# A change to a kernel

A Trainium2 kernel in raw Bass. Each change is traced through the code before it is run; then its result is given, and at the end why.

## The inputs

From the reference program:

~~~python
kernel_name = 'mk_flamingo_gated_d2_seqx_r4_fdd3f1'
~~~

The reference program's inputs, by name, type and shape:

~~~text
x: float32 [32, 128, 256]
ctx_1024: float32 [32, 128, 256]
mask_BxS2_ik0: int32 [32, 128]
g_xattn: float32 [2]
g_ffn: float32 [2]
L0_xattn_Wq: float32 [256, 256]
L0_xattn_bq: float32 [256]
L0_xattn_Wk: float32 [256, 256]
L0_xattn_bk: float32 [256]
L0_xattn_Wv: float32 [256, 256]
L0_xattn_bv: float32 [256]
L0_xattn_Wo: float32 [256, 256]
L0_xattn_bo: float32 [256]
L0_ffn_Wr: float32 [256, 8]
L0_ffn_br: float32 [8]
L0_ffn_W_up: float32 [4, 256, 682]
L0_ffn_b_up: float32 [4, 682]
L0_ffn_W_down: float32 [8, 682, 256]
L0_ffn_b_down: float32 [8, 256]
L1_xattn_w_sim: float32 [768]
L1_xattn_b_sim: float32 [1]
L1_xattn_W_qv: float32 [1024, 256]
L1_xattn_b_qv: float32 [256]
L1_ffn_wg: float32 [256, 8]
L1_ffn_W: float32 [8, 256, 256]
L1_ffn_b: float32 [8, 256]
~~~

## The kernel

This version passes the check below. Parts that the changes do not touch are left out, as marked.

~~~python
import numpy as np
import concourse.bass as bass
from concourse import mybir
from contextlib import ExitStack
F32 = mybir.dt.float32
BF16 = mybir.dt.bfloat16
I32 = mybir.dt.int32
ALU = mybir.AluOpType
ACT = mybir.ActivationFunctionType
AX = mybir.AxisListType
REDUCE_MAX = bass.bass_isa.ReduceOp.max
P = 128
BATCHES, SEQ, D = 32, 128, 256
# ... lines 14 to 17 left out
HALVES = D // P
# ... lines 19 to 39 left out
def setup(nc, S, T):
    with ExitStack() as ctx:
# ... lines 42 to 62 left out
        def _(pool):
            nc.gpsimd.memset(S["zero"][:], 0.0).then_inc(zeroed, 1)
            nc.gpsimd.memset(S["ident"][:], 0.0).then_inc(made, 1)
# ... lines 66 to 69 left out
            for m in (S["ident"], S["ident_b"]):
# ... lines 71 to 73 left out
        def _(dve):
            dve.wait_ge(loaded, 48)
            nc.vector.tensor_scalar(mask_add[:], mask_i[:], 0.0, MASKED, ALU.is_equal, ALU.mult).then_inc(masked, 1)
# ... lines 77 to 80 left out
def project_qkv(nc, S, T):
    with ExitStack() as ctx:
        sb = lambda n, s, d=F32: ctx.enter_context(nc.sbuf_tensor(n, s, d))
        sem = ctx.enter_context(Semaphores(nc)).new
        ident = S["ident"]
# ... lines 86 to 148 left out
        def _(pool):
            with pool.Fori(0, QUADS) as q:
                pool.wait_ge(moments_s, q + 1)
                nc.gpsimd.tensor_tensor(vareps[:], moments[:, :, 1], S["eps"][:], ALU.add).then_inc(vareps_s, 1)
# ... lines 153 to 155 left out
        def _(dve):
            def norm(q, par, n16, first):
# ... lines 158 to 168 left out
                for t in range(QUAD):
                    ins = nc.vector.tensor_scalar(xn[par][:, t, :], x_in[par][:, t, :], moments[:, t, 0:1], rstd[:, t:t + 1],
                                                  ALU.subtract, ALU.mult)
                ins.then_inc(xn_s, 1)
            def quad(q, par, first, fresh):
# ... lines 174 to 178 left out
                for h in range(HALVES):
                    dve.wait_ge(hi_s, 4 * q + (h + 1))
                    nc.vector.scalar_tensor_tensor(parts[par][:, 0, h, 1, :], ps_q[h][:], bias_qk[:, 0, h:h + 1],
                                                   parts[par][:, 0, h, 0, :], ALU.add, ALU.subtract).then_inc(lo_s, 1)
                for j in range(2):
# ... lines 184 to 186 left out
                    nc.vector.tensor_tensor(v_out[par][:, 2 * j:2 * j + 2, :], ps_v[j][:].rearrange("p (a d) -> p a d", a=2),
                                            bias_v[:], ALU.add).then_inc(v_s, 1)
                for h in range(HALVES):
                    dve.wait_ge(hi_s, 4 * q + (h + 3))
                    nc.vector.scalar_tensor_tensor(parts[par][:, 1, h, 1, :], ps_k[h][:], bias_qk[:, 1, h:h + 1],
                                                   parts[par][:, 1, h, 0, :], ALU.add, ALU.subtract).then_inc(lo_s, 1)
# ... lines 193 to 209 left out
        def _(act):
            def quad(q, par, first):
                for h in range(HALVES):
# ... lines 213 to 215 left out
                    nc.scalar.activation(xT[par][:, h, :], ps_x[h][:], ACT.Copy).then_inc(xt_s, 1)
# ... lines 217 to 233 left out
        def _(pe):
            def quad(q, par, n16, first):
# ... lines 236 to 238 left out
                for h in range(HALVES):
                    for t in range(QUAD):
                        ins = nc.tensor.transpose(ps_x[h][:, t * P:(t + 1) * P], xn[par][:, t, h * P:(h + 1) * P], ident[:])
# ... lines 242 to 245 left out
                for h in range(HALVES):
                    for t in range(QUAD):
                        ins = nc.tensor.transpose(ps_c[h][:, t * P:(t + 1) * P], c_in[par][:, t, h * P:(h + 1) * P], ident[:])
# ... lines 249 to 281 left out
    def plus(self, d):
        return Step(self.base, self.k + d)
    def count(self, per, extra):
        return self.base * (4 * per) + (self.k * per + extra)
    def dma(self, slots, per=1):
        return self.base * (4 // slots * 16 * per) + 16 * per * (self.k // slots + 1)
    def exists(self):
        return not isinstance(self.base, int) or 0 <= self.base * 4 + self.k < TILES
    def tile(self):
        return self.base * 4 + self.k
def wait(engine, semaphore, value):
    if not isinstance(value, int) or value > 0:
        engine.wait_ge(semaphore, value)
# ... lines 295 to 302 left out
def attention(nc, S, T):
    with ExitStack() as ctx:
        sb = lambda n, s, d=F32: ctx.enter_context(nc.sbuf_tensor(n, s, d))
        sem = ctx.enter_context(Semaphores(nc)).new
        ident, ident_b = S["ident"], S["ident_b"]
# ... lines 308 to 329 left out
        ps = [ctx.enter_context(nc.psum_tensor(f"pb{i}", [P, 512], F32)) for i in range(6)]
# ... lines 331 to 356 left out
        def _(sp):
# ... lines 358 to 362 left out
            def load_stacks(s):
                slot = s.k // 2 % 2
                wait(sp, st_ps, s.count(4, -8))
# ... lines 366 to 375 left out
            def load_tiles(s):
                slot = s.k % 2
                wait(sp, vw_s, s.count(1, -1))
                sp.dma_start(v_in[slot][:], v_t[:, bass.ds(s.tile(), 1), :].rearrange("p a d -> p (a d)")).then_inc(v_in_s[slot], 16)
                wait(sp, x1_s, s.count(1, -1))
# ... lines 381 to 401 left out
        def _(pool):
# ... lines 403 to 406 left out
            nc.gpsimd.tensor_scalar(bo[:], bo[:], S["tanh_g"][:, 0:1], None, ALU.mult).then_inc(thbo_s, 1)
# ... lines 408 to 412 left out
            def widen(s):
                slot = s.k % 2
                pool.wait_ge(v_in_s[slot], s.dma(2))
                wait(pool, ctx_ps, s.count(1, -1))
                nc.gpsimd.tensor_tensor(v_wide[slot][:, :, 0:HD], v_in[slot][:].rearrange("p (h d) -> p h d", h=HEADS),
                                        S["zero"][:, 0:D].rearrange("p (h d) -> p h d", h=HEADS), ALU.add).then_inc(vw_s, 1)
            def emit(s):
                if s.plus(1).exists():
                    widen(s.plus(1))
                if s.exists():
                    slot = s.k % 2
                    pool.wait_ge(x_in_s[slot], s.dma(2))
                    nc.gpsimd.tensor_tensor(x_res[slot][:], x_res[slot][:], bo[:], ALU.add).then_inc(xb_s, 1)
                if s.plus(-1).exists():
                    pool.wait_ge(mom_s, s.count(1, 0))
                    nc.gpsimd.tensor_tensor(vareps[:], moments[(s.k - 1) % 2][:, 1:2], S["eps"][:, 0:1], ALU.add).then_inc(ve_s, 1)
                    pool.wait_ge(ve_s, s.count(1, 0))
                    wait(pool, xn_s, s.count(1, -1))
# ... lines 431 to 434 left out
        def _(dve):
            def row_max(s, g):
                dve.wait_ge(s_ps, s.count(4, g + 1))
                wait(dve, nm_s, s.count(1, 0))
                nc.vector.tensor_reduce(neg_max[:, 4 * g:4 * g + 4], ps_s[g % 2][:].rearrange("p (h k) -> p h k", h=4),
                                        AX.X, ALU.max, negate=True).then_inc(max_s, 1)
            def split_max(s):
                dve.wait_ge(max_s, s.count(4, 4))
                wait(dve, nmT_ps, s.count(1, 0))
# ... lines 444 to 446 left out
            def max_out(s):
                dve.wait_ge(nmT_ps, s.count(1, 1))
                wait(dve, st_ps, s.count(4, 0))
                nc.vector.tensor_copy(nmT[:], ps_nmT).then_inc(nmT_s, 1)
            def normalise(s):
                heads = ps_ctxT[:].rearrange("p (h c) -> p h c", h=HEADS)
                dve.wait_ge(ctxT_ps, s.count(1, 1))
                nc.vector.reciprocal(inv_sum[:], heads[:, :, HD]).then_inc(inv_s, 1)
                dve.wait_ge(inv_s, s.count(1, 1))
                wait(dve, aT_ps, s.count(1, 0))
                nc.vector.tensor_tensor(attn[:].rearrange("p (h d) -> p h d", h=HEADS), heads[:, :, 0:HD],
                                        inv_sum[:].unsqueeze(2).broadcast_to([P, HEADS, HD]), ALU.mult).then_inc(attn_s, 1)
            def residual(s):
# ... lines 460 to 464 left out
                nc.vector.scalar_tensor_tensor(x1[slot][:], ps_o, S["tanh_g"][:, 0:1], x_res[slot][:],
                                               ALU.mult, ALU.add).then_inc(x1_s, 1)
# ... lines 467 to 470 left out
            def norm(s):
                slot = s.k % 2
                dve.wait_ge(rstd_s, s.count(1, 1))
                wait(dve, xnT_ps, s.count(1, -1))
                if s.plus(-2).exists():
                    dve.wait_ge(xn_out[slot], s.plus(-2).dma(2))
                nc.vector.tensor_scalar(xn[slot][:], x1[slot][:], moments[slot][:, 0:1], rstd[:],
                                        ALU.subtract, ALU.mult).then_inc(xn_s, 1)
# ... lines 479 to 501 left out
        def _(act):
            act.wait_ge(w_s, 64)
            def emit(s):
                if s.plus(-1).exists():
                    act.wait_ge(ctx_ps, s.count(1, 0))
                    wait(act, ctxT_ps, s.count(1, -1))
                    nc.scalar.activation(ctxT[:], ps_ctx[:], ACT.Copy).then_inc(ctxT_s, 1)
                if s.exists():
                    for g in range(4):
                        act.wait_ge(st_ps, s.count(4, g + 1))
                        if g < 2:
                            wait(act, ctx_ps, s.count(1, 0))
# ... lines 514 to 517 left out
                if s.plus(-2).exists():
                    act.wait_ge(xnT_ps, s.count(1, -1))
                    wait(act, lg_ps, s.count(1, -2))
                    nc.scalar.activation(xnT[:], ps_xnT.rearrange("p (h t) -> p h t", h=HALVES), ACT.Copy).then_inc(xnT_s, 1)
                if s.plus(-1).exists():
                    act.wait_ge(aT_ps, s.count(1, 0))
                    wait(act, o_ps, s.count(1, -1))
                    nc.scalar.activation(attnT[:], ps_aT.rearrange("p (h t) -> p h t", h=HALVES), ACT.Copy).then_inc(aT_s, 1)
# ... lines 526 to 531 left out
        def _(pe):
# ... lines 533 to 536 left out
            def scores(s, g):
# ... lines 538 to 540 left out
                wait(pe, max_s, s.count(4, g - 1))
# ... lines 542 to 545 left out
            def shifted(s, g):
                if g == 0:
                    pe.wait_ge(nmT_s, s.count(1, 1))
                wait(pe, exp_s, s.count(4, g - 1))
# ... lines 550 to 554 left out
            def context(s, g):
                pe.wait_ge(exp_s, s.count(4, g + 1))
                if g == 0:
                    pe.wait_ge(vw_s, s.count(1, 1))
                    wait(pe, ctxT_s, s.count(1, 0))
# ... lines 560 to 563 left out
            def emit(s):
# ... lines 565 to 580 left out
                if s.plus(-1).exists():
                    pe.wait_ge(ctxT_s, s.count(1, 0))
                    wait(pe, lg_s, s.count(1, -2))
                    for g in range(4):
                        ins = nc.tensor.transpose(ps_ctxT[:, g * P:(g + 1) * P], ctxT[:, g * P:(g + 1) * P], ident[:])
                    ins.then_inc(ctxT_ps, 1)
                if s.plus(-2).exists():
                    pe.wait_ge(xn_s, s.count(1, -1))
                    wait(pe, x1_s, s.count(1, -1))
                    for h in range(HALVES):
                        ins = nc.tensor.transpose(ps_xnT[:, h * P:(h + 1) * P], xn[s.k % 2][:, h * P:(h + 1) * P], ident[:])
# ... lines 592 to 594 left out
                if s.plus(-1).exists():
                    pe.wait_ge(attn_s, s.count(1, 0))
                    wait(pe, nmT_s, min_tile(s.count(1, 1)))
                    for h in range(HALVES):
                        ins = nc.tensor.transpose(ps_aT[:, h * P:(h + 1) * P], attn[:, h * P:(h + 1) * P], ident[:])
# ... lines 600 to 616 left out
            def max_T(s):
                pe.wait_ge(nm_s, s.count(1, 1))
                wait(pe, aT_s, s.count(1, -1))
# ... lines 620 to 631 left out
def route_top_k(nc, S, T):
    E, TT, N = EXPERTS, TOK_T, EXPERTS * TOK_T
    with ExitStack() as ctx:
# ... lines 635 to 647 left out
        count = sb("count", [P, 1], BF16)
# ... lines 649 to 665 left out
        ps = [ctx.enter_context(nc.psum_tensor(f"pc{i}", [P, 512], F32)) for i in range(6)]
        ps_l, ps_k, ps_n, ps_t, ps_c, ps_i = ps
        (lg_s, mx_s, sub_s, ex_s, sum_s, rec_s, sc_s, keyT_s, key_s, iota_s, tab_s, bit_s, thr0_s, cand_s, cnt_s, cntb_s, tot_s,
         step_s, thr_s, row_s, thrT_s, thrb_s, cmp_s, cnt1_s, red_s, scan_s, off_s, rank_s, early_s, mix_s, ch_s, cnt2_s, pos_s,
# ... lines 670 to 686 left out
        def _(pool):
# ... lines 688 to 701 left out
            for e in range(E):
# ... lines 703 to 705 left out
                nc.gpsimd.tensor_tensor(hot_v[e % 2][:, :, 1, :], hot_b[e % 2][:], tile_no[:], ALU.mult).then_inc(hott_s, 1)
        @block.scalar
        def _(act):
# ... lines 709 to 711 left out
            nc.scalar.activation(keys[:], ps_k[:, 0:2 * P], ACT.Copy).then_inc(key_s, 1)
        @block.vector
        def _(dve):
# ... lines 715 to 727 left out
            V.tensor_reduce(tmax[:], lg, AX.X, ALU.max).then_inc(mx_s, 1)
# ... lines 729 to 731 left out
            V.tensor_reduce(tsum[:], ex[:], AX.X, ALU.add).then_inc(sum_s, 1)
            dve.wait_ge(sum_s, 1)
            V.reciprocal(tsum[:], tsum[:]).then_inc(rec_s, 1)
            dve.wait_ge(rec_s, 1)
            V.tensor_tensor(score[:], ex[:], tsum[:].unsqueeze(2).broadcast_to([P, TT, E]), ALU.mult).then_inc(sc_s, 1)
            dve.wait_ge(key_s, 1)
            dve.wait_ge(bit_s, 8)
            with dve.Fori(0, KEY_BITS) as i:
# ... lines 740 to 742 left out
                V.tensor_scalar(junk[:], keys[:], cand[:].bitcast(F32), None, ALU.is_ge, ALU.add,
                                accum_out=count_f[:]).then_inc(cnt_s, 1)
# ... lines 745 to 747 left out
                V.tensor_scalar(step[:], ps_n[:, 0:1], CAP - 0.5, bit_f[:, bit], ALU.is_ge, ALU.mult).then_inc(step_s, 1)
# ... lines 749 to 751 left out
            V.tensor_copy(thr_row[:], thr[0:E, :].bitcast(F32).broadcast_to([E, P])).then_inc(row_s, 1)
# ... lines 753 to 758 left out
            def ranks(ps_c, done):
                tot = ps_c[:, N:]
                V.tensor_tensor_scan(scan[:].rearrange("p e t -> p (e t)"), S["keep"][:].rearrange("p e t -> p (e t)"), tot, 0.0,
                                     ALU.mult, ALU.add).then_inc(scan_s, 1)
# ... lines 763 to 765 left out
                V.tensor_tensor(rank[:], scan[:], ps_c[:, 0:N].rearrange("p (e t) -> p e t", e=E), ALU.add).then_inc(rank_s, 1)
# ... lines 767 to 769 left out
            V.tensor_reduce(n_above[:], ps_t[:, N:2 * N].rearrange("p (e t) -> p e t", e=E), AX.X, ALU.add).then_inc(red_s, 1)
            ranks(ps_c, 0)
            dve.wait_ge(red_s, 1)
            V.tensor_tensor(rank[:], rank[:], n_above[:].unsqueeze(2).broadcast_to([P, E, TT]), ALU.add).then_inc(early_s, 1)
            dve.wait_ge(early_s, 1)
            V.scalar_tensor_tensor(early[:].rearrange("p e t -> p (e t)"), rank[:].rearrange("p e t -> p (e t)"), CAP - 0.5,
                                   equal[:].rearrange("p e t -> p (e t)"), ALU.is_lt, ALU.mult).then_inc(mix_s, 1)
            dve.wait_ge(mix_s, 1)
            V.tensor_tensor(chosen[:], early[:], above[:], ALU.add).then_inc(ch_s, 1)
            dve.wait_ge(cnt2_s, 1)
            ranks(ps_i, 1)
            V.tensor_scalar(rank[:], rank[:], 2.0 * TOKENS, None, ALU.add).then_inc(pos_s, 1)
            dve.wait_ge(pos_s, 1)
            V.scalar_tensor_tensor(pos_i[:].rearrange("p e t -> p (e t)"), chosen[:].rearrange("p e t -> p (e t)"), -2.0 * TOKENS,
                                   rank[:].rearrange("p e t -> p (e t)"), ALU.mult, ALU.add).then_inc(posi_s, 1)
# ... lines 785 to 790 left out
            for e in range(E):
# ... lines 792 to 800 left out
                V.tensor_scalar(hot_v[par][:, :, 0, :], hot_b[par][:], part_no[:], None, ALU.mult).then_inc(hotv_s, 1)
# ... lines 802 to 804 left out
            V.scalar_tensor_tensor(idx_i[:], idx_f[:, :, 1, :], float(P), idx_f[:, :, 0, :], ALU.mult, ALU.add).then_inc(idxi_s, 1)
        @block.tensor
        def _(pe):
            for t in range(TT):
                ins = nc.tensor.transpose(ps_l[:, t * E:(t + 1) * E], S["logitsT"][:, t * P:(t + 1) * P], S["ident"][0:E, 0:E])
            ins.then_inc(lg_s, 1)
            pe.wait_ge(sc_s, 1)
            for j in range(2):
                ins = nc.tensor.transpose(ps_k[:, j * P:(j + 1) * P], score[:, j * SEG:(j + 1) * SEG, :].rearrange("p t e -> p (t e)"),
                                          S["ident"][:])
# ... lines 815 to 819 left out
            pe.wait_ge(row_s, 1)
            nc.tensor.transpose(ps_t[:, 0:E], thr_row[:], S["ident"][0:E, 0:E]).then_inc(thrT_s, 1)
# ... lines 822 to 837 left out
def expert_choice_ffn(nc, S, T):
# ... lines 839 to 842 left out
    with ExitStack() as ctx:
        sb = lambda n, s, d=F32: ctx.enter_context(nc.sbuf_tensor(n, s, d))
        sem = ctx.enter_context(Semaphores(nc)).new
        ident = S["ident"]
# ... lines 847 to 893 left out
        def _(pool):
# ... lines 895 to 902 left out
            def add(e, par):
# ... lines 904 to 906 left out
                for c in range(ST):
                    pool.indirect_dma_start(
                        out=T["resid"], out_offset=bass.IndirectOffsetOnAxis(ap=S["idx"][:, e, c:c + 1], axis=0),
                        in_=y[par][:, c, :], in_offset=None, compute_op=ALU.add).then_inc(added, 16)
            gather(0, 0, True)
            gather(1, 1, True)
            for e in range(EXPERTS):
                add(e, e % 2)
# ... lines 915 to 918 left out
        def _(dve):
            for i in range(2):
                nc.vector.memset(mid[i][MT - 1][:], 1.0).then_inc(one_s, 1)
            def emit(g, first, last):
                for par in range(2):
# ... lines 924 to 929 left out
                    nc.vector.tensor_scalar(gate[par][:], rows[par][:, :, bass.ds(g * 2 + (D + par), 1)].rearrange("p c a -> p (c a)"),
                                            S["tanh_g"][:, 2:3], None, ALU.mult).then_inc(gate_s, 1)
                    dve.wait_ge(gate_s, e + 1)
                    for c in range(ST):
# ... lines 934 to 937 left out
                        nc.vector.tensor_scalar(y[par][:, c, :], ps_y[c // 2][:, c % 2 * D:(c % 2 + 1) * D], gate[par][:, c:c + 1],
                                                None, ALU.mult).then_inc(y_s, 1)
            groups(dve, emit)
        @block.scalar
        def _(act):
            act.wait_ge(one_s, 2)
            def emit(g, first, last):
                for par in range(2):
# ... lines 946 to 949 left out
                    nc.scalar.activation(gT[par][:, 0, :], ps_t[0][:], ACT.Copy).then_inc(gT_s, 1)
# ... lines 951 to 960 left out
        def _(pe):
            def turn(e, par, n16, first):
# ... lines 963 to 965 left out
                for h in range(HALVES):
                    for c in range(ST):
                        ins = nc.tensor.transpose(ps_t[h][:, c * P:(c + 1) * P], rows[par][:, c, h * P:(h + 1) * P], ident[:])
# ... lines 969 to 990 left out
                                               w_dn[par][0:n, m, :], start=(m == 0), stop=(m == MT - 1))
                    if c % 2:
                        ins.then_inc(y_ps, 1)
            def emit(g, first, last):
                for par in range(2):
                    e = g * 2 + par
                    up(g, e, par, first)
                    if not (last and par == 1):
                        turn(e + 1, 1 - par, (g + (1 + par)) * 16 * ST, False)
                    down(g, e, par, first)
            turn(0, 0, 16 * ST, True)
            groups(pe, emit)
ROW1 = D + 4
DROPPED = 2 * TOKENS
def deep_steps(engine, emit, head, tail):
    for k in range(-head, 8):
        emit(Step(0, k))
    with engine.Fori(2, TILES // 4 - 1) as base:
        for k in range(4):
            emit(Step(base, k))
    for k in range(4 + tail):
        emit(Step(TILES // 4 - 1, k))
def bidirectional_attention(nc, S, T):
    E, HEAD, TAIL = EXPERTS, 3, 10
    with ExitStack() as ctx:
        sb = lambda n, s, d=F32: ctx.enter_context(nc.sbuf_tensor(n, s, d))
        four = lambda n, s, d=F32: [sb(f"{n}{i}", s, d) for i in range(4)]
        sem = ctx.enter_context(Semaphores(nc)).new
        ident = S["ident"]
        w_f = sb("w_f", [P, 4, HALVES, D])
        w_sim = sb("w_sim", [P, 3, HALVES])
        w1_row, b_sim = sb("w1_row", [P, D]), sb("b_sim", [P, 1])
        b_qv = sb("b_qv", [P, D])
        wg = sb("wg", [P, HALVES, EXPERTS])
        x_in, c_in, xb = four("dx_in", [P, D]), four("dc_in", [P, D]), four("dxb", [P, D])
        enc = four("enc", [P, D + 1])
        stats, moments = four("d_stats", [P, 6]), four("d_moments", [P, 2])
        vareps, rstd = four("d_vareps", [P, 1]), four("d_rstd", [P, 1])
        stats4, moments4 = four("d_stats4", [P, 6]), four("d_moments4", [P, 2])
        vareps4 = four("d_vareps4", [P, 1])
        encT, encW, hqT, ehqT = (four(n, [P, HALVES, P]) for n in ("encT", "encW", "hqT", "ehqT"))
        cT = four("d_cT", [P, HALVES, P])
        neg_max, row_sum, inv = four("d_neg_max", [P, 1]), four("d_row_sum", [P, 1]), four("d_inv", [P, 1])
# ... lines 1034 to 1040 stand in the diff
        rows = sb("d_rows", [P, TILES, ROW1])
        lgT = sb("r_lgT", [EXPERTS, QUAD, P])
        prob, first = sb("r_prob", [P, QUAD, E]), sb("r_first", [P, QUAD, E])
        rev_i, rev = sb("r_rev_i", [P, QUAD, E], I32), sb("r_rev", [P, QUAD, E])
        base_i, base = sb("r_base_i", [P, QUAD, E], I32), sb("r_base", [P, QUAD, E])
        tok_i = sb("r_tok_i", [P, TILES], I32)
        tmax, tsum, inv_e, pmax, best = (sb("r_" + n, [P, QUAD]) for n in ("tmax", "tsum", "inv", "pmax", "best"))
        chosen = sb("r_chosen", [P, QUAD, E], BF16)
        seen = sb("r_seen", [P, E])
        rank, kept, place = sb("r_rank", [P, QUAD, E]), sb("r_kept", [P, QUAD, E]), sb("r_place", [P, QUAD, E])
        slot = sb("r_slot", [P, QUAD])
        dest = sb("r_dest", [P, QUAD, 1], I32)
        pool_spare, route_spare = sb("r_pool_spare", [P, 1]), sb("r_spare", [P, 1])
        ps = [ctx.enter_context(nc.psum_tensor(f"pe{i}", [P, 512], F32)) for i in range(8)]
        ps_t, ps_sim, ps_route, ps_hq, ps_out, ps_row, ps_col, ps_x4 = ps
        ps_a, ps_lg = ps_sim, ps_x4
        w_s, one_s, thb_s, tab_s = sem("pe_w"), sem("pe_one"), sem("pe_thb"), sem("pe_tab")
        x_in_s, c_in_s = [sem(f"pe_xin{i}") for i in range(4)], [sem(f"pe_cin{i}") for i in range(4)]
        (t_ps, enc_s, encT_s, cT_s, encW_s, sim_ps, max_s, exp_s, inv_s, an_s, a_ps, aT_s, hq_ps, hqT_s, ehqT_s, prod_s, s1_s, v_s,
         vmax_s, vsub_s, vexp_s, row_ps, invb_s, row_s, col_ps, col_s, wc_s, out_ps, x3_s, st_s, mom_s, ve_s, rstd_s, st4_s,
         mom4_s, ve4_s, rstd4_s, xn4_s, x4_ps, x4T_s, lg_ps, lg_s, xb_s, keep_s, stored_s) = (sem("pe_" + n) for n in (
            "t_ps", "enc", "encT", "cT", "encW", "sim_ps", "max", "exp", "inv", "an", "a_ps", "aT", "hq_ps", "hqT", "ehqT",
            "prod", "s1", "v", "vmax", "vsub", "vexp", "row_ps", "invb", "row", "col_ps", "col", "wc", "out_ps", "x3", "st", "mom", "ve",
            "rstd", "st4", "mom4", "ve4", "rstd4", "xn4", "x4_ps", "x4T", "lg_ps", "lg", "xb", "keep", "stored"))
        lt_ps, sub_s, pexp_s, chosen_s, cnt_ps, dest_s, sent_s, free_s, chain = (sem("pr_" + n) for n in (
            "lt_ps", "sub", "exp", "chosen", "cnt_ps", "dest", "sent", "free", "chain"))
        block = ctx.enter_context(nc.Block())
        x_t = T["resid"].rearrange("(t p) d -> p t d", p=P)
        c_t = T["ctx"].rearrange("(t p) d -> p t d", p=P)
        out_t = T["out"].rearrange("(t p) d -> p t d", p=P)
        one = lambda ap: ap.rearrange("p a d -> p (a d)")
        def quad_of(s, k):
            return s.plus(-k)
        def at(u, per, extra):
            return u.base * per + (u.k // 4 * per + extra)
        @block.sync
        def _(sp):
            def load(s):
                slot4 = s.k % 4
                wait(sp, enc_s, s.count(1, -3))
                wait(sp, xb_s, s.count(1, -3))
                sp.dma_start(x_in[slot4][:], one(x_t[:, bass.ds(s.tile(), 1), :])).then_inc(x_in_s[slot4], 16)
                wait(sp, hq_ps, s.count(1, -3))
# ... lines 1084 to 1104 left out
        def _(pool):
# ... lines 1106 to 1111 left out
            def power(u, mom, mom_sem, ve, ve_sem, out, out_sem):
                pool.wait_ge(mom_sem, u.count(1, 1))
                G.tensor_tensor(ve[u.k % 4][:], mom[u.k % 4][:, 1:2], S["eps"][:, 0:1], ALU.add).then_inc(ve_sem, 1)
# ... lines 1115 to 1118 left out
            def emit(s):
# ... lines 1120 to 1125 left out
                if u.exists():
                    pool.wait_ge(enc_s, u.count(1, 1))
                    wait(pool, s1_s, u.count(1, -3))
                    G.tensor_tensor(prod[u.k % 4][:], enc[u.k % 4][:, 0:D], w1_row[:], ALU.mult).then_inc(prod_s, 1)
                if s.exists():
                    pool.wait_ge(v_s, s.count(1, 1))
                    pool.wait_ge(x_in_s[slot4], s.dma(4))
                    wait(pool, x3_s, s.count(1, -3))
                    G.tensor_tensor(xb[slot4][:], x_in[slot4][:], b_qv[:], ALU.add).then_inc(xb_s, 1)
                    G.partition_all_reduce(v_max[slot4][:], v[slot4][:], P, REDUCE_MAX).then_inc(vmax_s, 1)
                u = s.plus(-3)
                if u.exists():
                    power(u, moments4, mom4_s, vareps4, ve4_s, rstd4_out, rstd4_s)
                u = s.plus(3)
                if u.exists():
                    power(u, moments, mom_s, vareps, ve_s, rstd_out, rstd_s)
                for k, sent in ((3, (0,)), (0, (1,)), (1, (2, 3))):
                    u = quad_of(s, 11 + (k + 1) % 4)
                    if s.k % 4 == k and u.exists():
                        pool.wait_ge(dest_s, at(u, 1, 1))
                        for j in sent:
                            pool.indirect_dma_start(out=T["slots"], out_offset=bass.IndirectOffsetOnAxis(ap=dest[:, j, :], axis=0),
                                                    in_=rows[:, u.tile() + j, :], in_offset=None,
                                                    bounds_check=TOKENS - 1, oob_is_err=False).then_inc(sent_s, 16)
            G.memset(pool_spare[:], 0.0).then_inc(free_s, 1)
            pool.wait_ge(w_s, 96)
            G.tensor_scalar(b_qv[:], b_qv[:], S["tanh_g"][:, 1:2], None, ALU.mult).then_inc(thb_s, 1)
            pool.wait_ge(thb_s, 1)
            for tile in range(-HEAD, TILES + TAIL):
                emit(Step(0, tile))
            pool.wait_ge(sent_s, 16 * TILES)
        @block.vector
        def _(dve):
            V = nc.vector
            def statistics(u):
                i = u.k % 4
                dve.wait_ge(x_in_s[i], u.dma(4))
                V.bn_stats(stats[i][:], x_in[i][:]).then_inc(st_s, 1)
                settle(nc, S, dve, st_s, u.count(1, 1))
                V.bn_aggr(moments[i][:], stats[i][:]).then_inc(mom_s, 1)
            def normalise(u):
                i = u.k % 4
                dve.wait_ge(mom_s, u.count(1, 1))
# ... lines 1169 to 1177 stand in the diff
                    V.tensor_scalar(encW[u.k % 4][:, h, :], encT[u.k % 4][:, h, :], w_sim[:, 2, h:h + 1], w_sim[:, 1, h:h + 1],
                                    ALU.mult, ALU.add).then_inc(encW_s, 1)
            def row_max(u):
                i = u.k % 4
                dve.wait_ge(sim_ps, u.count(1, 1))
                V.tensor_reduce(neg_max[i][:], ps_sim[:, 0:P], AX.X, ALU.max, negate=True).then_inc(max_s, 1)
                dve.wait_ge(s1_s, u.count(1, 1))
                dve.wait_ge(max_s, u.count(1, 1))
                V.tensor_scalar(v[i][:], s1[i][:], b_sim[:], neg_max[i][:], ALU.add, ALU.subtract).then_inc(v_s, 1)
            def sub_max(u):
# ... lines 1188 to 1199 stand in the diff
                V.tensor_copy(hc_col[i][:], ps_col[:, 0:HALVES]).then_inc(col_s, 1)
                dve.wait_ge(col_s, u.count(1, 1))
                for h in range(HALVES):
                    V.scalar_tensor_tensor(w_c[i][:, h, :], w_f[:, 3, h, :], hc_col[i][:, h:h + 1], w_f[:, 0, h, :],
                                           ALU.mult, ALU.add).then_inc(wc_s, 1)
            def scale_a(u):
                i = u.k % 4
                dve.wait_ge(exp_s, u.count(1, 1))
                V.reciprocal(inv[i][:], row_sum[i][:]).then_inc(inv_s, 1)
                dve.wait_ge(inv_s, u.count(1, 1))
                V.tensor_scalar(a_n[i][:], a_w[i][:], inv[i][:], None, ALU.mult).then_inc(an_s, 1)
            def product(u):
                i = u.k % 4
                dve.wait_ge(hqT_s, u.count(1, 1))
                V.tensor_tensor(ehqT[i][:], hqT[i][:], encT[i][:], ALU.mult).then_inc(ehqT_s, 1)
            def residual(u):
                i = u.k % 4
                dve.wait_ge(out_ps, u.count(1, 1))
                dve.wait_ge(xb_s, u.count(1, 1))
                wait(dve, keep_s, u.count(1, -3))
                V.scalar_tensor_tensor(row4[i][:, 0:D], ps_out[:, 0:D], S["tanh_g"][:, 1:2], xb[i][:], ALU.mult, ALU.add).then_inc(x3_s, 1)
                dve.wait_ge(x3_s, u.count(1, 1))
                V.bn_stats(stats4[i][:], row4[i][:, 0:D]).then_inc(st4_s, 1)
            def aggregate(u):
                i = u.k % 4
                settle(nc, S, dve, st4_s, u.count(1, 1))
                V.bn_aggr(moments4[i][:], stats4[i][:]).then_inc(mom4_s, 1)
            def normalise4(u):
                i = u.k % 4
                dve.wait_ge(mom4_s, u.count(1, 1))
                dve.wait_ge(rstd4_s, u.count(1, 1))
                V.tensor_copy(row4[i][:, D:D + 1], moments4[i][:, 0:1])
                V.tensor_scalar(xn4[i][:], row4[i][:, 0:D], moments4[i][:, 0:1], row4[i][:, D + 1:D + 2],
                                ALU.subtract, ALU.mult).then_inc(xn4_s, 1)
            LINKS = 13
            over_e = lambda m: m[:].unsqueeze(2).broadcast_to([P, QUAD, E])
            flat = lambda m: m[:].rearrange("p t e -> p (t e)")
            route = lambda i: ps_route[:, i * QUAD * E:(i + 1) * QUAD * E].rearrange("p (t e) -> p t e", e=E)
            def link(u, i, ins):
                ins.then_inc(chain, 1)
                dve.wait_ge(chain, at(u, LINKS, i))
            def route_shift(u):
                dve.wait_ge(lt_ps, at(u, 1, 1))
                link(u, 1, V.tensor_reduce(tmax[:], route(0), AX.X, ALU.max))
                V.tensor_tensor(prob[:], route(0), over_e(tmax), ALU.subtract).then_inc(sub_s, 1)
            def route_choose(u):
                dve.wait_ge(pexp_s, at(u, 1, 1))
                link(u, 2, V.tensor_reduce(tsum[:], prob[:], AX.X, ALU.add))
                link(u, 3, V.reciprocal(inv_e[:], tsum[:]))
                link(u, 4, V.tensor_tensor(prob[:], prob[:], over_e(inv_e), ALU.mult))
                link(u, 5, V.tensor_reduce(pmax[:], prob[:], AX.X, ALU.max))
                link(u, 6, V.tensor_tensor(first[:], prob[:], over_e(pmax), ALU.is_equal))
                link(u, 7, V.tensor_tensor(first[:], first[:], rev[:], ALU.mult))
                link(u, 8, V.tensor_reduce(best[:], first[:], AX.X, ALU.max))
                V.tensor_tensor(chosen[:], first[:], over_e(best), ALU.is_equal).then_inc(chosen_s, 1)
            def route_place(u):
                dve.wait_ge(cnt_ps, at(u, 1, 1))
                link(u, 9, V.tensor_tensor(rank[:], route(1), seen[:].unsqueeze(1).broadcast_to([P, QUAD, E]), ALU.add))
                V.tensor_tensor(seen[:], seen[:], ps_route[:, 2 * QUAD * E:2 * QUAD * E + E], ALU.add)
                V.tensor_tensor(place[:], rank[:], base[:], ALU.add)
                link(u, 10, V.scalar_tensor_tensor(flat(kept), flat(rank), CAP - 0.5, flat(chosen), ALU.is_lt, ALU.mult))
                link(u, 11, V.tensor_tensor(place[:], place[:], kept[:], ALU.mult))
                V.tensor_scalar(rows[:, bass.ds(u.tile(), QUAD), D + 2], pmax[:], S["tanh_g"][:, 3:4], None, ALU.mult)
                link(u, 12, V.tensor_reduce(slot[:], place[:], AX.X, ALU.add))
                dve.wait_ge(free_s, at(u, 1, 1))
                link(u, 13, V.tensor_scalar(dest[:, :, 0], slot[:], float(DROPPED), None, ALU.add))
                dve.wait_ge(keep_s, u.count(1, 4))
                V.memset(route_spare[:], 0.0).then_inc(dest_s, 1)
# ... lines 1268 to 1283 stand in the diff
                    route_shift(quad_of(s, 8))
                if s.k % 4 == 1 and quad_of(s, 9).exists():
                    route_choose(quad_of(s, 9))
                if s.k % 4 == 2 and quad_of(s, 10).exists():
                    route_place(quad_of(s, 10))
                if s.plus(-3).exists():
                    aggregate(s.plus(-3))
                if s.plus(1).exists():
                    weigh(s.plus(1))
                if s.plus(-2).exists():
                    fold(s.plus(-2))
                if now:
                    product(s)
                if s.plus(3).exists():
                    statistics(s.plus(3))
                if s.plus(2).exists():
                    normalise(s.plus(2))
            dve.wait_ge(one_s, 4)
            dve.wait_ge(tab_s, 3)
            V.tensor_copy(rev[:], rev_i[:])
            V.tensor_copy(base[:], base_i[:])
            V.memset(seen[:], 0.0)
            V.tensor_copy(rows[:, :, D + 3], tok_i[:]).then_inc(tab_s, 1)
            dve.wait_ge(tab_s, 4)
            dve.wait_ge(w_s, 96)
            deep_steps(dve, emit, HEAD, TAIL)
        @block.scalar
        def _(act):
            def copy(dst, src, s_):
                nc.scalar.activation(dst, src, ACT.Copy).then_inc(s_, 1)
            def emit(s):
                halves = lambda p: p.rearrange("p (h t) -> p h t", h=HALVES)
                i = s.k % 4
# ... lines 1317 to 1322 stand in the diff
                    act.wait_ge(xn4_s, u4.count(1, 1))
                    copy(one(rows[:, bass.ds(u4.tile(), 1), 0:D + 2]), row4[j][:], keep_s)
                if s.plus(-1).exists():
                    v_i = (s.k - 1) % 4
                    act.wait_ge(vsub_s, s.count(1, 0))
                    nc.scalar.activation(v_exp[v_i][:], v_sub[v_i][:], ACT.Exp).then_inc(vexp_s, 1)
                if s.exists():
                    act.wait_ge(a_ps, s.count(1, 1))
                    copy(aT[i][:], ps_a[:, P:2 * P], aT_s)
                u = s.plus(1)
                if u.exists():
                    act.wait_ge(t_ps, u.count(1, 1))
                    copy(encT[u.k % 4][:], halves(ps_t[:, 0:D]), encT_s)
                    copy(cT[u.k % 4][:], halves(ps_t[:, D:2 * D]), cT_s)
                if u4.exists():
                    act.wait_ge(x4_ps, u4.count(1, 1))
                    copy(x4T[j][:], halves(ps_x4[:, 0:D]), x4T_s)
# ... lines 1340 to 1345 stand in the diff
                    copy(lgT[:, j, :], ps_lg[0:EXPERTS, D:D + P], lg_s)
                u = quad_of(s, 8)
                if s.k % 4 == 0 and u.exists():
                    act.wait_ge(sub_s, at(u, 1, 1))
                    nc.scalar.activation(prob[:], prob[:], ACT.Exp).then_inc(pexp_s, 1)
            deep_steps(act, emit, HEAD, TAIL)
        @block.tensor
        def _(pe):
            M = nc.tensor
            def emit(s):
                i = s.k % 4
                if s.exists():
                    pe.wait_ge(encW_s, s.count(2, 2))
                    pe.wait_ge(cT_s, s.count(1, 1))
                    wait(pe, aT_s, s.count(1, 0))
                    for h in range(HALVES):
                        ins = M.matmul(ps_sim[:, 0:P], encW[i][:, h, :], cT[i][:, h, :], start=(h == 0), stop=(h == HALVES - 1))
                    ins.then_inc(sim_ps, 1)
                u = s.plus(-3)
                if u.exists():
                    pe.wait_ge(ehqT_s, u.count(1, 1))
                    pe.wait_ge(wc_s, u.count(2, 2))
                    wait(pe, x3_s, u.count(1, 0))
                    n, j = 0, u.k % 4
                    for op, w in ((hqT[j], w_f[:, 1]), (ehqT[j], w_f[:, 2]), (encT[j], w_c[j][:])):
                        for h in range(HALVES):
                            ins = M.matmul(ps_out[:, 0:D], op[:, h, :], w[:, h, :], start=(n == 0), stop=(n == 5))
                            n += 1
                    ins.then_inc(out_ps, 1)
                if s.exists():
                    pe.wait_ge(an_s, s.count(1, 1))
                    M.transpose(ps_a[:, P:2 * P], a_n[i][:], ident[:]).then_inc(a_ps, 1)
                u = s.plus(1)
                if u.exists():
                    j = u.k % 4
                    pe.wait_ge(enc_s, u.count(1, 1))
                    pe.wait_ge(c_in_s[j], u.dma(4))
                    wait(pe, cT_s, u.count(1, 0))
                    for h in range(HALVES):
                        M.transpose(ps_t[:, h * P:(h + 1) * P], enc[j][:, h * P:(h + 1) * P], ident[:])
                    for h in range(HALVES):
                        ins = M.transpose(ps_t[:, D + h * P:D + (h + 1) * P], c_in[j][:, h * P:(h + 1) * P], ident[:])
                    ins.then_inc(t_ps, 1)
                u = s.plus(-4)
                if u.exists():
                    pe.wait_ge(xn4_s, u.count(1, 1))
                    wait(pe, lg_s, u.count(1, 0))
                    for h in range(HALVES):
                        ins = M.transpose(ps_x4[:, h * P:(h + 1) * P], xn4[u.k % 4][:, h * P:(h + 1) * P], ident[:])
                    ins.then_inc(x4_ps, 1)
                u = s.plus(-1)
                if u.exists():
                    pe.wait_ge(vexp_s, u.count(1, 1))
                    wait(pe, row_s, u.count(1, 0))
                    M.matmul(ps_row[0:1, 0:D + 1], v_exp[u.k % 4][:], enc[u.k % 4][:], start=True, stop=True).then_inc(row_ps, 1)
# ... lines 1401 to 1409 stand in the diff
                    wait(pe, hqT_s, s.count(1, 0))
                    for h in range(HALVES):
                        ins = M.matmul(ps_hq[:, h * P:(h + 1) * P], c_in[i][:, h * P:(h + 1) * P], aT[i][:], start=True, stop=True)
                    ins.then_inc(hq_ps, 1)
                u = s.plus(-4)
                if u.exists():
                    pe.wait_ge(x4T_s, u.count(1, 1))
                    for h in range(HALVES):
                        ins = M.matmul(ps_lg[0:EXPERTS, D:D + P], wg[:, h, :], x4T[u.k % 4][:, h, :], start=(h == 0), stop=(h == HALVES - 1))
                    ins.then_inc(lg_ps, 1)
                u = quad_of(s, 7)
                if s.k % 4 == 3 and u.exists():
                    pe.wait_ge(lg_s, u.count(1, 4))
                    wait(pe, chain, at(u, 13, -3))
                    M.matmul(ps_route[:, 0:E], lgT[:, 0, :], ident[0:E, 0:E], start=True, stop=True)
                    for t in range(1, QUAD):
                        ins = M.transpose(ps_route[:, t * E:(t + 1) * E], lgT[:, t, :], ident[0:E, 0:E])
                    ins.then_inc(lt_ps, 1)
                u = quad_of(s, 10)
                if s.k % 4 == 2 and u.exists():
                    pe.wait_ge(chosen_s, at(u, 1, 1))
                    C = QUAD * E
                    for t in range(QUAD):
                        M.matmul(ps_route[:, C + t * E:C + (t + 1) * E], S["before"][:], chosen[:, t, :], start=True, stop=(t == 0))
                        for r in range(t):
                            M.matmul(ps_route[:, C + t * E:C + (t + 1) * E], S["ones_b"][:], chosen[:, r, :], start=False, stop=(r == t - 1))
                    for t in range(QUAD):
                        ins = M.matmul(ps_route[:, 2 * C:2 * C + E], S["ones_b"][:], chosen[:, t, :], start=(t == 0), stop=(t == QUAD - 1))
                    ins.then_inc(cnt_ps, 1)
            pe.wait_ge(w_s, 96)
            deep_steps(pe, emit, HEAD, TAIL)
def first_choice_ffn(nc, S, T):
    ST = CAP // P
    with ExitStack() as ctx:
        sb = lambda n, s, d=F32: ctx.enter_context(nc.sbuf_tensor(n, s, d))
        two = lambda n, s, d=F32: [sb(f"{n}{i}", s, d) for i in range(2)]
        sem = ctx.enter_context(Semaphores(nc)).new
        rows, xn, rT = [sb(f"g_rows{i}", [P, ST, ROW1]) for i in range(4)], two("g_xn", [P, ST, D]), two("g_rT", [P, HALVES, CAP])
        w, bias = two("g_w", [P, HALVES, D]), two("g_b", [P, D])
        yb, y, idx = two("g_yb", [P, ST, D]), two("g_y", [P, ST, D]), two("g_idx", [P, ST], I32)
        ps = [ctx.enter_context(nc.psum_tensor(f"pg{i}", [P, 512], F32)) for i in range(8)]
        w_in, sent = ([sem(f"pg_{n}{i}") for i in range(2)] for n in ("w", "sent"))
# ... lines 1452 to 1480 left out
        def _(act):
            def emit(e, par, n16, first, last):
                for h in range(HALVES):
# ... lines 1484 to 1486 left out
                    nc.scalar.activation(rT[par][:, h, :], ps[par * 2 + h][:], ACT.Copy).then_inc(rT_s, 1)
# ... lines 1488 to 1490 left out
        def _(dve):
            def norm(e, par, n16, first):
# ... lines 1493 to 1495 left out
                for c in range(ST):
                    nc.vector.tensor_scalar(xn[par][:, c, :], rows[e % 4][:, c, 0:D], rows[e % 4][:, c, D:D + 1], rows[e % 4][:, c, D + 1:D + 2],
                                            ALU.subtract, ALU.mult).then_inc(xn_s, 1)
            def emit(e, par, n16, first, last):
# ... lines 1500 to 1504 left out
                nc.vector.tensor_scalar(idx[par][:], rows[e % 4][:, :, D + 3], -1.0, float(TOKENS), ALU.mult, ALU.add).then_inc(idx_s, 1)
                dve.wait_ge(w_in[par], n16 * 2)
                for j in range(2):
                    dve.wait_ge(y_ps, e * 2 + (j + 1))
                    nc.vector.tensor_tensor(yb[par][:, 2 * j:2 * j + 2, :], ps[4 + par * 2 + j][:].rearrange("p (c d) -> p c d", c=2),
                                            bias[par][:].unsqueeze(1).broadcast_to([P, 2, D]), ALU.add).then_inc(yb_s, 1)
                    dve.wait_ge(yb_s, e * 2 + (j + 1))
                    for c in (2 * j, 2 * j + 1):
                        nc.vector.scalar_tensor_tensor(y[par][:, c, :], yb[par][:, c, :], rows[e % 4][:, c, D + 2:D + 3],
                                                       rows[e % 4][:, c, 0:D], ALU.mult, ALU.add).then_inc(y_s, 1)
# ... lines 1515 to 1518 left out
        def _(pe):
            def turn(e, par, first):
# ... lines 1521 to 1523 left out
                for h in range(HALVES):
                    for c in range(ST):
                        ins = nc.tensor.transpose(ps[par * 2 + h][:, c * P:(c + 1) * P], xn[par][:, c, h * P:(h + 1) * P], S["ident"][:])
# ... lines 1527 to 1543 left out
def program(nc, T):
    with ExitStack() as ctx:
        def keep(name, shape, dtype=F32):
            return ctx.enter_context(nc.sbuf_tensor("s_" + name, shape, dtype))
        S = {name: keep(name, shape, dtype) for name, shape, dtype in (
            ("ident", [P, P], F32), ("ident_b", [P, P], BF16), ("minus_half", [P, QUAD], F32), ("eps", [P, QUAD], F32), ("spare", [P, 1], F32), ("tanh_g", [P, 4], F32),
# ... lines 1550 to 1592 left out
~~~

## The check

Each version is built for the chip and then run in the instruction-level simulator with its race detector on. The run must end, and the outputs must be finite and agree with the reference within bounds. A version can fail by a data race, a semaphore race, a deadlock, NaN or inf, wrong values, a read of memory that it has not written, or a refusal by the build. The simulator fills memory that was never written with NaN and refuses most reads of bytes that still belong to an earlier tile.

## Change 1, to the kernel above

~~~diff
--- before.py
+++ after.py
@@ -1034,7 +1034,7 @@
         a_w, a_n, aT = four("a_w", [P, P]), four("a_n", [P, P]), four("d_aT", [P, P])
         prod = four("d_prod", [P, D])
         s1, v, v_max, v_sub, v_exp = (four("d_" + n, [P, 1]) for n in ("s1", "v", "vmax", "vsub", "vexp"))
-        inv_b, hc_row, hc_col = four("d_inv_b", [1, 1]), four("d_hc_row", [1, D]), four("d_hc_col", [P, HALVES])
+        inv_b, hc_row, hc_col = four("d_inv_b", [1, 1]), four("d_hc_row", [1, D + 1]), four("d_hc_col", [P, HALVES])
         w_c = four("d_w_c", [P, HALVES, D])
         row4 = four("d_row4", [P, D + 2])
         xn4, x4T = four("d_xn4", [P, D]), four("d_x4T", [P, HALVES, P])
@@ -1169,9 +1169,6 @@
                 dve.wait_ge(rstd_s, u.count(1, 1))
                 V.tensor_scalar(enc[i][:, 0:D], x_in[i][:], moments[i][:, 0:1], rstd[i][:],
                                 ALU.subtract, ALU.mult).then_inc(enc_s, 1)
-            def dot_w1(u):
-                dve.wait_ge(prod_s, u.count(1, 1))
-                V.tensor_reduce(s1[u.k % 4][:], prod[u.k % 4][:], AX.X, ALU.add).then_inc(s1_s, 1)
             def weigh(u):
                 dve.wait_ge(encT_s, u.count(1, 1))
                 for h in range(HALVES):
@@ -1188,12 +1185,10 @@
                 i = u.k % 4
                 dve.wait_ge(vmax_s, u.count(1, 1))
                 V.tensor_tensor(v_sub[i][:], v[i][:], v_max[i][:], ALU.subtract).then_inc(vsub_s, 1)
-            def context_row(u):
+            def context_sum(u):
                 i = u.k % 4
-                dve.wait_ge(row_ps, u.count(1, 1))
-                V.reciprocal(inv_b[i][:], ps_row[0:1, D:D + 1]).then_inc(invb_s, 1)
-                dve.wait_ge(invb_s, u.count(1, 1))
-                V.tensor_scalar(hc_row[i][:], ps_row[0:1, 0:D], inv_b[i][:], None, ALU.mult).then_inc(row_s, 1)
+                dve.wait_ge(row_s, u.count(1, 1))
+                V.reciprocal(inv_b[i][:], hc_row[i][:, D:D + 1]).then_inc(invb_s, 1)
             def fold(u):
                 i = u.k % 4
                 dve.wait_ge(col_ps, u.count(1, 1))
@@ -1268,16 +1263,15 @@
             def emit(s):
                 now = s.exists()
                 if now:
-                    dot_w1(s)
                     row_max(s)
                 if s.plus(-4).exists():
                     normalise4(s.plus(-4))
                 if now:
                     scale_a(s)
+                if s.plus(-2).exists():
+                    context_sum(s.plus(-2))
                 if s.plus(-1).exists():
                     sub_max(s.plus(-1))
-                if s.plus(-2).exists():
-                    context_row(s.plus(-2))
                 if s.plus(-3).exists():
                     residual(s.plus(-3))
                 if s.k % 4 == 0 and quad_of(s, 8).exists():
@@ -1317,6 +1311,8 @@
                 u4 = s.plus(-4)
                 j = u4.k % 4
                 if s.exists():
+                    act.wait_ge(prod_s, s.count(1, 1))
+                    nc.scalar.activation(prod[i][:], prod[i][:], ACT.Copy, accum_out=s1[i][:]).then_inc(s1_s, 1)
                     act.wait_ge(max_s, s.count(1, 1))
                     nc.scalar.activation(a_w[i][:], ps_sim[:, 0:P], ACT.Exp, bias=neg_max[i][:], accum_out=row_sum[i][:]).then_inc(exp_s, 1)
                 if u4.exists():
@@ -1340,6 +1336,10 @@
                 if s.exists():
                     act.wait_ge(hq_ps, s.count(1, 1))
                     copy(hqT[i][:], halves(ps_hq[:, 0:D]), hqT_s)
+                u = s.plus(-1)
+                if u.exists():
+                    act.wait_ge(row_ps, u.count(1, 1))
+                    copy(hc_row[u.k % 4][:], ps_row[0:1, 0:D + 1], row_s)
                 if u4.exists():
                     act.wait_ge(lg_ps, u4.count(1, 1))
                     wait(act, lt_ps, at(u4.plus(-j), 1, 0))
@@ -1401,9 +1401,10 @@
                 u = s.plus(-2)
                 if u.exists():
                     pe.wait_ge(row_s, u.count(1, 1))
+                    pe.wait_ge(invb_s, u.count(1, 1))
                     wait(pe, col_s, u.count(1, 0))
                     for h in range(HALVES):
-                        ins = M.matmul(ps_col[:, h:h + 1], hc_row[u.k % 4][:, h * P:(h + 1) * P], ident[0:1, 0:1], start=True, stop=True)
+                        ins = M.matmul(ps_col[:, h:h + 1], hc_row[u.k % 4][:, h * P:(h + 1) * P], inv_b[u.k % 4][:], start=True, stop=True)
                     ins.then_inc(col_ps, 1)
                 if s.exists():
                     pe.wait_ge(aT_s, s.count(1, 1))
~~~

### Trace

1. The diff, hunk by hunk.
- Hunk 1: `hc_row` grows from `[1, D]` to `[1, D + 1]`, 257 fp32, four slots.
- Hunk 2: VectorE `dot_w1` goes, with its `prod_s` wait, its reduce into `s1` and its `s1_s` increment.
- Hunk 3: `context_row` becomes `context_sum`: waits `row_s`, reciprocal of `hc_row[i][:, D:D + 1]` into `inv_b`, increments `invb_s`. VectorE's `row_ps` and `invb_s` waits, its read of `ps_row` and its `row_s` increment go.
- Hunk 4: `dot_w1(s)` is dropped; `context_sum(s-2)` stands before `sub_max(s-1)`.
- Hunk 5: ScalarE waits `prod_s`, copies `prod` in place with `accum_out=s1[i]`, increments `s1_s`.
- Hunk 6: ScalarE waits `row_ps`, copies `ps_row[0:1, 0:D + 1]` into `hc_row`, increments `row_s`.
- Hunk 7: TensorE also waits `invb_s`; the moving operand becomes `inv_b` instead of `ident[0:1, 0:1]`.

2. Values and legality. The matmul gives `hc_row[k]·inv_b` in `ps_col[:, h]`, the product VectorE formed before. `inv_b` is `[1, 1]` fp32 in SBUF on partition 0, matching the stationary operand's one partition. Column 256 of `hc_row` is written by the 257-wide copy before the reciprocal, through `row_s`. The Trainium skill, "ScalarE activation tables", states that the accumulator output adds the fp32 results along the free dimension, so `s1` is the row sum. The copy reads 257 columns, inside one 512-column bank. Each `hc_row` slot grows by four bytes.

3. Counts. `count(1, 1)` of tile t is t + 1. `s1_s`, `row_s` and `invb_s` each keep one incrementing engine and one increment per tile. Tile 0 waits for 1; at base 2, k 0 (tile 8) `row_max` waits `s1_s` ≥ 9; the last tile waits for TILES. Hunk 6 in tail step TILES serves tile TILES−1. No second source can meet these waits.

4. Deadlock? Engine orders in step s:
- ScalarE: s1(s), exp(s), keep(s−4), vexp(s−1), aT(s), encT/cT(s+1), x4T, hqT(s), row(s−1), lgT.
- VectorE: row_max(s), normalise4, scale_a(s), context_sum(s−2), sub_max(s−1), residual(s−3), …, fold(s−2), product(s).
- TensorE: sim(s), out(s−3), a_ps(s), t_ps(s+1), x4, row_ps(s−1), col(s−2), hq(s), lg.

`row_max` increments `max_s` before it waits `s1_s`, and s1(s) needs only `prod_s`, which VectorE needed at the same place before. `context_sum(s−2)` needs row(s−2) from ScalarE step s−1, which needs `row_ps` and `hq_ps` from TensorE step s−1. col(s−2) needs `invb_s`, raised early in VectorE step s. row_ps(s−1) waits `row_s` ≥ s−1, raised in ScalarE step s−1. Every new edge points backwards or to an earlier place in the step, so no cycle forms.

5. `ps_row` bank. TensorE writes tile u after `wait(pe, row_s, u.count(1, 0))`, the completion of ScalarE's copy of tile u−1. ScalarE reads after `act.wait_ge(row_ps, u.count(1, 1))`. VectorE no longer touches the bank. Both directions are ordered.

6. `prod[i]`. GpSimdE writes it, ScalarE reads and rewrites it after `prod_s`. GpSimdE's next write to the slot, tile u, has `wait(pool, s1_s, u.count(1, -3))`: for u = 4 that is 1, the completion of ScalarE's copy of tile 0. That covers the new in-place write too.

7. `s1[i]` rewritten by ScalarE for tile s while VectorE's `tensor_scalar` of tile s−4 still reads? Before, both sat on VectorE. ScalarE in step s−1 waits `vsub_s` ≥ `count(1, 0)` = s−1, the completion of `sub_max(s−2)`. That instruction waited `vmax_s` ≥ s−1, raised by GpSimdE after `pool.wait_ge(v_s, s.count(1, 1))` for tile s−2, so `v_s` ≥ s−1. The read of tile s−4 is increment s−3. For s = 4: ScalarE step 3 waits `vsub_s` ≥ 3, implying `v_s` ≥ 3 against the needed 1. The chain is made of semaphores throughout, so the overwrite comes later.

8. `hc_row[u%4]` rewritten by ScalarE in step u+1. Earlier readers are the reciprocal and the col matmuls of tile u−4. TensorE issues col(u−4) in step u−2 after `invb_s` ≥ u−3. ScalarE waits `row_ps` ≥ u+1, raised by a matmul in TensorE step u+1. The Trainium skill, "PSUM — Partial Sum Buffer", states that matmuls start and complete in program order, so col(u−4) is finished. A second chain exists: row_ps(u) follows sim and out waits, and out(u−4) in step u−1 waits `wc_s`, which follows `col_ps` through `fold`. Tile 4, slot 0: row_ps(4) in step 5 is issued after out(0) in step 3 waited `wc_s` ≥ 2. Both readers are done.

9. `inv_b[i]`, now read by TensorE. The read follows `pe.wait_ge(invb_s, u.count(1, 1))`. VectorE rewrites the slot for tile u in step u+2; `fold(u−4)` in step u−2 waited `col_ps` ≥ u−3, the last col matmul. The removed `dve.wait_ge(invb_s, …)` guarded only the removed `tensor_scalar`. The write against the older write is covered by `col_ps` following `invb_s`.

10. Removed orderings. `context_row` made VectorE wait `row_ps`; `context_sum` waits `row_s`, which follows `row_ps` of the same tile, so `enc` and `v_exp` reads by row_ps(s−2) remain known to VectorE in step s. `dot_w1` made VectorE wait `prod_s`; `row_max` waits `s1_s`, which follows `prod_s`. So `normalise(s+2)` still rewrites `enc` slot of tile s−2 after its readers. Did ScalarE or TensorE learn anything through VectorE's old `row_s`? It implied `row_max(u+2)` done by col(u); `invb_s` comes from the same step, after `scale_a`. It also implied `sub_max(u+1)`, whose `vsub_s` TensorE already has through `vexp_s` for row_ps(u+1), issued just before col(u). The row_ps(u) wait formerly implied VectorE step u+1 progress; a_ps(u+1) earlier in that step waits `an_s`, and `vexp_s` covers `sub_max(u)`.

11. ScalarE neighbours. s1(s) and exp(s) are consecutive, both with `accum_out`, on disjoint operands (`prod`, `s1` against `ps_sim`, `neg_max`, `a_w`, `row_sum`). Neither reads the other's output. Whether the accumulator restarts per instruction, the Trainium skill does not say for ScalarE; the printed lines pass no accumulated state between them. The row copy shares no memory with hqT or lgT. `w1_row` readiness lies in GpSimdE's `w_s` wait, untouched.

12. Weighing. Counts agree, no cycle forms, and each new access has a semaphore chain. The riskiest ordering is ScalarE's rewrite of `s1[i]` with no direct wait, closed by `act.wait_ge(vsub_s, s.count(1, 0))` in the previous step. The residual risk is a builder check on Copy with `accum_out`. The forecast is a pass.

Verdict before the run: it passes the check (chance of passing: 77 in 100).

### Result

The version passed the check.

## Why change 1 passed

A near version failed with a data race:

~~~text
PsumBankConflict: PSUM bank conflict (core 0): Activation READ(pe5) and the earlier DVE READ(pe5) both use PSUM bank 5, partitions 0-31, and nothing orders them: the earlier instruction is DVE instruction #913 and engine Activation is only synchronized with DVE instructions through #910.
Prior Instruction I-5906 : DVE Reciprocal wait:S[pe_row_ps]>=1 out=[dt.float32@d_inv_b0_set:[[1, 1], [1, 1]]] in=[dt.float32@pe5_set+256:[[512, 1], [1, 1]]]  update:S[pe_invb]++1
Current Instruction I-6804 : ACT Activation wait:S[pe_row_ps]>=1 out=[dt.float32@d_hc_row0_set:[[256, 1], [1, 256]]] in=[dt.float32@pe5_set:[[512, 1], [1, 256]], 0, 1, 0] func=ActivationFunctionType.Copy  update:S[pe_row]++1
~~~

From that version to this one:

~~~diff
--- before.py
+++ after.py
@@ -1035,5 +1035,5 @@
         prod = four("d_prod", [P, D])
         s1, v, v_max, v_sub, v_exp = (four("d_" + n, [P, 1]) for n in ("s1", "v", "vmax", "vsub", "vexp"))
-        inv_b, hc_row, hc_col = four("d_inv_b", [1, 1]), four("d_hc_row", [1, D]), four("d_hc_col", [P, HALVES])
+        inv_b, hc_row, hc_col = four("d_inv_b", [1, 1]), four("d_hc_row", [1, D + 1]), four("d_hc_col", [P, HALVES])
         w_c = four("d_w_c", [P, HALVES, D])
         row4 = four("d_row4", [P, D + 2])
@@ -1188,6 +1188,6 @@
             def context_sum(u):
                 i = u.k % 4
-                dve.wait_ge(row_ps, u.count(1, 1))
-                V.reciprocal(inv_b[i][:], ps_row[0:1, D:D + 1]).then_inc(invb_s, 1)
+                dve.wait_ge(row_s, u.count(1, 1))
+                V.reciprocal(inv_b[i][:], hc_row[i][:, D:D + 1]).then_inc(invb_s, 1)
             def fold(u):
                 i = u.k % 4
@@ -1269,4 +1269,6 @@
                 if now:
                     scale_a(s)
+                if s.plus(-2).exists():
+                    context_sum(s.plus(-2))
                 if s.plus(-1).exists():
                     sub_max(s.plus(-1))
@@ -1285,6 +1287,4 @@
                 if s.plus(-2).exists():
                     fold(s.plus(-2))
-                if s.plus(-1).exists():
-                    context_sum(s.plus(-1))
                 if now:
                     product(s)
@@ -1340,5 +1340,5 @@
                 if u.exists():
                     act.wait_ge(row_ps, u.count(1, 1))
-                    copy(hc_row[u.k % 4][:], ps_row[0:1, 0:D], row_s)
+                    copy(hc_row[u.k % 4][:], ps_row[0:1, 0:D + 1], row_s)
                 if u4.exists():
                     act.wait_ge(lg_ps, u4.count(1, 1))
@@ -1398,5 +1398,4 @@
                     pe.wait_ge(vexp_s, u.count(1, 1))
                     wait(pe, row_s, u.count(1, 0))
-                    wait(pe, invb_s, u.count(1, 0))
                     M.matmul(ps_row[0:1, 0:D + 1], v_exp[u.k % 4][:], enc[u.k % 4][:], start=True, stop=True).then_inc(row_ps, 1)
                 u = s.plus(-2)
~~~

The fragile place is the bank of `ps_row`, `pe5`. The matmul writes 257 columns: the row in 0:256 and the sum in column 256. Two engines need them, and the passing version lets only ScalarE touch the bank, through `copy(hc_row[u.k % 4][:], ps_row[0:1, 0:D + 1], row_s)`. VectorE takes the sum from SBUF after `dve.wait_ge(row_s, u.count(1, 1))`.

In the near version VectorE ran `V.reciprocal(inv_b[i][:], ps_row[0:1, D:D + 1])` and ScalarE copied `ps_row[0:1, 0:D]`. Both waited on `row_ps` ≥ 1 and neither on the other. The message names that pair: I-5906 at `pe5_set+256` and I-6804, bank 5, partitions 0-31.

The rule comes from the Trainium skill, "PSUM — Partial Sum Buffer", and the message agrees: two engines must not use one bank and quadrant unordered, even as two reads of disjoint columns. That page reports an error status and wrong read data on trn2.

The original kernel had VectorE as the only reader of that bank, with TensorE ordered by `row_ps` and `row_s`. With a single reader again, `wait(pe, row_s, u.count(1, 0))` orders TensorE's next write, so the near version's extra `invb_s` wait there is not needed. No chip run is shown.

The trace in hindsight. The forecast was right. Step 5 decided it: VectorE no longer touches `ps_row`, and `row_ps` and `row_s` order ScalarE and TensorE. It did not state the rule on two reads, and step 12 ranked the `s1[i]` rewrite above this bank.

Step 11 says "`w1_row` readiness lies in GpSimdE's `w_s` wait". That wait is printed, but the load of `w1_row` is left out, so the claim was a guess. Step 4 relied on left-out GpSimdE and SP lines. Step 8 cited matmul completion order, but its semaphore chain (`wc_s` ≥ 2 for tile 0) carries the case.

The pass settles the builder's acceptance of Copy with `accum_out` and the simulator's accumulator restart; the chip was not run.

To carry over. When a PSUM read moves to another engine, list every engine that still touches that bank and quadrant, reads of other columns included. Check that one engine reads it alone or that a semaphore orders the readers against each other, not just against the matmul.
